# Patch embedding, windowed and anchor attention, and a top-2 expert layer

A Trainium2 kernel in raw Bass, and a series of changes to it. Each change is traced through the code, then its result is given.

Sixteen images are cut into patches, embedded and handled as six groups of up to 114 tokens, which move through a software pipeline written as a loop over `t` on PE, VectorE and ScalarE. PE does every transpose and product into eight PSUM banks `ps[0]` to `ps[7]`, each shared in turn by several stages. ScalarE and VectorE copy the banks out, apply the features, windows and normalisations, and route each token to two of eight experts; GpSimd and the DMA queues build and move rows. After the loop PE runs tiles of 128 routed tokens through the experts. Nothing is ordered implicitly between engines: each handover is a semaphore that a producer raises with `then_inc` and a consumer awaits with `wait_ge` at a given count.

## The inputs

The reference program's inputs, by name, type and shape:

~~~text
x: float32 [16, 3, 96, 96]
cls_tok: float32 [1, 1, 192]
L0_tok_W_emb: float32 [768, 192]
L0_tok_b_emb: float32 [192]
L0_tok_pos_embedding: float32 [1, 37, 192]
L0_tok_cls_token: float32 [1, 1, 192]
L0_attn_qkv_w: float32 [576, 192]
L0_attn_out_w: float32 [192, 192]
L0_attn_anchor_q: float32 [1, 12, 192]
L0_attn_w_local: float32 []
L0_attn_w_stride: float32 []
L0_attn_w_global: float32 []
L0_ffn_Wg: float32 [192, 8]
L0_ffn_W1: float32 [8, 192, 768]
L0_ffn_b1: float32 [8, 768]
L0_ffn_W2: float32 [8, 768, 192]
L0_ffn_b2: float32 [8, 192]
~~~

## The kernel

This version passes the check below. Parts that the changes do not touch are left out, as marked.

~~~python
from contextlib import ExitStack
import numpy as np
import concourse.bass as bass
from concourse import mybir
F32 = mybir.dt.float32
F32R = mybir.dt.float32r
I32 = mybir.dt.int32
U32 = mybir.dt.uint32
ALU = mybir.AluOpType
ACT = mybir.ActivationFunctionType
AX = mybir.AxisListType
IMAGES = 16
CH, SIDE, PATCH = 3, 96, 16
GRID = SIDE // PATCH
D = 192
SEQ = GRID * GRID + 2
TOK = IMAGES * SEQ
PER = 3
GTOK = PER * SEQ
GROUPS = -(-IMAGES // PER)
HALF = D // 2
HEADS, HD = 12, 16
HH = HEADS // 2
ANCH = 12
HA = HH * ANCH
WIN, STRIDE = 12, 3
KS = 4
KCH = CH * PATCH * PATCH // 128
E, DF = 8, 768
FCH = DF // 128
TOP = 2
SLOTS = 128
REGION = -(-TOK // SLOTS)
EXTRA = (TOP * TOK - 1) // SLOTS
TILES = E + EXTRA
EMPTY = E * REGION
ROW = D + 2
PASS = DF // 2
AHEAD = 4
WARM = 10
HEAD = 128
TAIL = D - HEAD
BIAS_LO = 96
END = BIAS_LO + 1
NS = 6
EPS_LN = 1e-5
EPS_DEN = 1e-6
ROWS = IMAGES * GRID
def group(g):
    n = min(PER, IMAGES - PER * g)
    return g * GTOK, n * SEQ, n
CONSTS = {
    "ident": (128, 128),
    "band": (GTOK + 1, GTOK),
    "blk": (HALF, HALF),
    "ablk": (HA, HALF),
    "vmask": (GTOK, 2 * PER),
    "strided": (GTOK, GTOK),
    "tri": (GTOK, E * E),
    "before": (GTOK, GTOK),
# ... lines 61 to 67 left out
OFF = {}
# ... lines 69 to 72 left out
CONST_COLS = _at
def constants():
    c = np.zeros((128, CONST_COLS), np.float32)
    def put(name, a):
        p, n = CONSTS[name]
        c[:p, OFF[name]:OFF[name] + n] = a.reshape(p, n)
# ... lines 79 to 103 left out
def build(nc, x, cls_tok, w_emb, b_emb, pos_emb, cls0, qkv_w, out_w, anchor_q, w_loc, w_str, w_glo,
          wg, w1, b1, w2, b2, consts, out):
    sent = nc.dram_tensor("sent", (EMPTY + 1, SLOTS, ROW), F32).ap()
    sums = nc.dram_tensor("sums", (TOK + SLOTS, D), F32).ap()
    halves = nc.dram_tensor("halves", (2, E, DF), F32).ap()
    with ExitStack() as ctx:
        def pool(stack):
            def sb(name, shape, dt=F32):
                return stack.enter_context(nc.sbuf_tensor(name, shape, dt))
            return sb
        def sem(name):
            return ctx.enter_context(nc.semaphore(name))
        ps = [ctx.enter_context(nc.psum_tensor(f"ps{i}", [128, 512], F32)) for i in range(8)]
# ... lines 117 to 122 left out
        epsv = sb("epsv", [GTOK, 1])
        ones = sb("ones", [GTOK, 128])
        lead = sb("lead", [1, 1])
        row = sb("row", [GTOK, GROUPS, TOP, ROW])
        blank = sb("blank", [SLOTS, ROW])
# ... lines 128 to 163 left out
        XW = PER * (GTOK + SEQ)
# ... lines 165 to 217 left out
        def const(name):
            p, n = CONSTS[name]
            return cst[:p, OFF[name]:OFF[name] + n]
# ... lines 221 to 300 left out
        dv_places = sem("dv_places")
        dv_both = sem("dv_both")
        dv_diff = sem("dv_diff")
        dv_row = sem("dv_row")
# ... lines 305 to 322 left out
        ac_v = sem("ac_v")
        ac_keys_turned = sem("ac_keys_turned")
        ac_local_queries = sem("ac_local_queries")
        ac_strided_queries = sem("ac_strided_queries")
# ... lines 327 to 349 left out
        def patches_of(wh, k):
            return xT[:, k, :].rearrange("p (b s) -> p b s", s=SEQ)[:, :, 2:SEQ].rearrange(
                "p b (i w) -> p w i b", w=GRID)[:, 3 * wh:3 * wh + 3]
        def patch_rows(c, wh):
            return xr[:, 3 * wh:3 * wh + 3, c * PATCH:(c + 1) * PATCH, :]
        def image_rows(c, wh):
            return ximg[:, c, :, 3 * PATCH * wh:3 * PATCH * (wh + 1)].rearrange("p y (w x) -> p w y x", x=PATCH)
        def load_rows(engine, c, i):
            engine.dma_start(ximg[i * IMAGES:(i + 1) * IMAGES, c].rearrange("p y w -> p (y w)"),
                             x.rearrange("b c (i y) w -> c i b (y w)", y=PATCH)[c, i]).then_inc(x_in[c], 16)
        def turned(u):
            return ps[u % 4][:, 0:3 * ROWS].rearrange("p (w i b) -> p w i b", w=3, b=IMAGES)
        def own_columns(g, kind, imgs):
            return qx[:, g % 2, kind].rearrange("p i (b x) -> p i b x", x=GTOK + SEQ)[:, :, 0:imgs, 0:SEQ]
        def xhat_bank(g):
            return ps[7] if g >= 4 else ps[g % 2]
        def by_image(bank, n, imgs):
            return bank.rearrange("p (i t) -> p i t", i=2)[:, :, 0:n].rearrange("p i (b s) -> p i b s", s=SEQ)
        w1lo = w1s[:].bitcast(F32R)
        def patches_over(engine):
            engine.wait_ge(pe_patch_turned, 2 * KCH)
        def turning_over(engine):
            engine.wait_ge(pe_weights_turned, 6)
            engine.wait_ge(pe_base, 1)
        def embedding_over(engine):
            engine.wait_ge(pe_embedded, GROUPS)
        def attention_over(engine):
            engine.wait_ge(pe_heads, GROUPS)
# ... lines 378 to 406 left out
            def load_w2(e):
                sp.dma_start(w2s[:, e], w2[e].rearrange("(k p) c -> p k c", p=128)).then_inc(w2_in, 16)
# ... lines 409 to 420 left out
            def repeat_high(e):
                sp.wait_ge(ac_w1_high, e + 1)
                sp.dma_start(w1hi[TAIL:128, e, 1, :].bitcast(F32), w1hi[0:TAIL, e, 1, :].bitcast(F32)).then_inc(dup_in, 16)
# ... lines 424 to 434 left out
            for j in range(NS):
                load_tile(j)
            for g in range(GROUPS):
                t0, n, _ = group(g)
                sp.wait_ge(dv_first, g + 1)
                sp.dma_start(sums[t0:t0 + n, :], first[0:n, g, :]).then_inc(sums_in, 16)
            for e in range(E - 2, E):
                repeat_high(e)
            sp.wait_ge(dv_tab, 1)
            for j in range(NS, TILES):
                sp.wait_ge(pe_tile_turned, j - NS + 1)
                sp.wait_ge(added, 16 * (j - NS + 1))
                load_tile(j)
            sp.wait_ge(added, 16 * TILES)
            flat = out.rearrange("b s d -> (b s) d")
            sp.dma_start(flat.rearrange("(q r) c -> q (r c)", q=IMAGES),
                         sums[0:TOK].rearrange("(q r) c -> q (r c)", q=IMAGES)).then_inc(out_done, 16)
            sp.wait_ge(out_done, 16)
        @block.tensor
        def _(pe):
            pe.wait_ge(dv_one, 1)
            for n in range(WARM):
                pe.matmul(ps[4][:, 0:128], ones[:], ones[:], start=True, stop=True)
            pe.wait_ge(ident_in, 16)
            def turn_patches(k):
                for wh in range(2):
                    u = 2 * k + wh
                    if wh:
                        pe.wait_ge(ac_patch_rows, k // 2 + 1)
                    else:
                        pe.wait_ge(dv_patch_rows, k // 2 + 1)
                    if u >= 4:
                        pe.wait_ge(ac_patches if wh else dv_patches, k - 1)
                    for w in range(3):
                        last = pe.transpose(ps[u % 4][:, w * ROWS:(w + 1) * ROWS],
                                            xr[:, 3 * wh + w, 8 * k:8 * k + 8, :].rearrange("p y x -> p (y x)"),
                                            ident[0:ROWS, 0:ROWS])
                    last.then_inc(pe_patch_turned, 1)
            def embed_part(g, k):
                t0, n, _ = group(g)
                ins = pe.matmul(ps[6 + g % 2][0:n, 0:D], xT[:, k, t0:t0 + n], wemb[:, k, :],
                                start=(k == 0), stop=(k == KCH - 1))
                if k == KCH - 1:
                    ins.then_inc(pe_embedded, 1)
            def first_parts(k):
                if k == 0:
                    pe.wait_ge(wemb_in, 16)
                    pe.wait_ge(dv_class_zero, 1)
                pe.wait_ge(dv_patches, k + 1)
                pe.wait_ge(ac_patches, k + 1)
                for g in range(2):
                    embed_part(g, k)
            for k in range(KCH):
                turn_patches(k)
                if k >= 2:
                    first_parts(k - 2)
            first_parts(KCH - 2)
            first_parts(KCH - 1)
            pe.wait_ge(consts_in, 16)
            pe.wait_ge(pos_in, 64)
            for k, part in enumerate((posa, posb)):
                last = pe.matmul(ps[5][0:GTOK, 0:D], const("repeat"), part[:], start=(k == 0), stop=(k == 1))
            last.then_inc(pe_base, 1)
            def turn_projections():
                pe.wait_ge(qkvw_in, 16)
                pe.wait_ge(ac_base, 1)
                for i in range(2):
                    for r3 in range(2):
                        for r in range(3):
                            last = pe.transpose(ps[2 + 2 * i + r3][0:HALF, r * HALF:(r + 1) * HALF],
                                                qkvw[:, 3 * r3 + r, i * HALF:(i + 1) * HALF], ident[0:HALF, 0:HALF])
                        last.then_inc(pe_weights_turned, 1)
            def turn_anchors():
                pe.wait_ge(outw_in, 16)
                pe.wait_ge(ac_weights, 3)
                for i in range(2):
                    for r in range(2):
# ... lines 512 to 516 left out
                for i in range(2):
                    anchors = aqT[:, i].rearrange("p h d -> p (h d)")
                    pe.transpose(ps[5][0:HALF, i * HA:(i + 1) * HA], anchors, ident[0:HA, 0:HA])
                    last = pe.matmul(ps[5][0:GTOK, 160 + i * HALF:160 + (i + 1) * HALF], ones[0:HA, 0:GTOK], anchors,
                                     start=True, stop=True)
                last.then_inc(pe_weights_turned, 1)
            def embed(g):
                pe.wait_ge(dv_embedded, g - 1)
                for k in range(KCH):
                    embed_part(g, k)
            def xhat_turn(g):
                t0, n, _ = group(g)
                pe.wait_ge(dv_xhat, g + 1)
                if g >= 4:
                    pe.wait_ge(dv_embedded, GROUPS)
                    pe.wait_ge(ac_xhat_turned, g)
                elif g >= 2:
                    pe.wait_ge(ac_xhat_turned, g - 1)
                for i in range(2):
                    last = pe.transpose(xhat_bank(g)[0:HALF, i * GTOK:i * GTOK + n],
                                        xn[0:n, g, i * HALF:(i + 1) * HALF], ident[0:n, 0:n])
                last.then_inc(pe_xhat_turned, 1)
            turn_projections()
            xhat_turn(0)
            def project_qkv(g):
                t0, n, _ = group(g)
                if g == 0:
                    pe.wait_ge(ac_weights, 4)
                pe.wait_ge(ac_xhat_turned, g + 1)
                if g >= 2:
                    pe.wait_ge(ac_strided_queries, g - 1)
                elif g == 1:
                    pe.wait_ge(dv_features, 1)
                if g >= 1:
                    pe.wait_ge(ac_keys_turned, g)
                for i in range(2):
                    last = pe.matmul(ps[2][0:n, 0:2 * D], xhT[:, i, t0:t0 + n], wT[:, i, 0:2 * D],
                                     start=(i == 0), stop=(i == 1))
                last.then_inc(pe_qk, 1)
                for i in range(2):
                    last = pe.matmul(ps[3][0:n, 0:D], xhT[:, i, t0:t0 + n], wT[:, i, 2 * D:3 * D],
                                     start=(i == 0), stop=(i == 1))
                last.then_inc(pe_v, 1)
            def project_out(g):
                t0, n, _ = group(g)
                pe.wait_ge(ac_heads, g + 1)
                pe.wait_ge(ac_from_anchors, min(g + 2, GROUPS))
                for i in range(2):
                    last = pe.matmul(ps[0][0:n, 0:D], oT[:, g % 2, i, 0:n], woT[:, i, :], start=(i == 0), stop=(i == 1))
                last.then_inc(pe_projected, 1)
            def outputs(g, i):
                t0, n, imgs = group(g)
                w = max(n, HALF)
                pe.wait_ge(dv_keys_values, 4 * g + 4)
                pe.wait_ge(dv_windows, 4 * g + 4)
                pe.wait_ge(gp_head_values, HH * (g + 1))
                pe.wait_ge(ac_from_anchors, g + 1)
                if g >= 1:
                    pe.wait_ge(ac_heads, g)
                else:
                    pe.wait_ge(ac_xhat_turned, GROUPS)
                o = ps[7][0:HALF, i * GTOK:i * GTOK + w]
                for hh in range(HH):
                    pe.matmul(o, vexp[0:n, g % 2, i * HH + hh, :], at[0:n, g % 2, i * HH + hh, 0:w],
                              start=(hh == 0), stop=False, skip_group_check=True)
                for kind in range(2):
                    for b in range(imgs):
                        last = pe.matmul(o, kvb[:, g % 2, i, kind * PER + b, :],
                                         qx[:, g % 2, kind, i, b * GTOK:b * GTOK + w],
                                         start=False, stop=(kind == 1 and b == imgs - 1), skip_group_check=True)
                if i == 1:
                    last.then_inc(pe_heads, 1)
            def key_sums(g):
                t0, n, _ = group(g)
                pe.wait_ge(dv_features, g + 1)
                if g >= 1:
                    pe.wait_ge(dv_key_sums, g)
                else:
                    pe.wait_ge(ac_weights, 6)
                pe.matmul(ps[4][0:n, 0:D], band[:, 0:n], ktok[:, g % KS, :], start=True, stop=True)
                pe.matmul(ps[4][0:n, D:2 * D], strided[0:n, 0:n], ktok[0:n, g % KS, :], start=True, stop=True).then_inc(pe_key_sums, 1)
            def turn_keys(g):
                t0, n, _ = group(g)
                pe.wait_ge(ac_v, g + 1)
                for i in range(2):
                    last = pe.transpose(ps[3][0:HALF, i * GTOK:i * GTOK + n], ktok[0:n, g % KS, i * HALF:(i + 1) * HALF],
                                        ident[0:n, 0:n])
                last.then_inc(pe_keys_turned, 1)
            def turn_queries(g):
                t0, n, imgs = group(g)
                pe.wait_ge(dv_queries, g + 1)
                pe.wait_ge(dv_features, min(g + 2, GROUPS))
                for kind in range(2):
                    for i in range(2):
                        c = (2 * kind + i) * GTOK
                        last = pe.transpose(ps[2][0:HALF, c:c + n], qsc[0:n, g % 2, kind, i * HALF:(i + 1) * HALF],
                                            ident[0:n, 0:n])
                last.then_inc(pe_queries_turned, 1)
                if g == 0:
                    pe.wait_ge(ac_xhat_turned, 4)
                if g >= 4:
                    pe.wait_ge(dv_logits, g - 3)
                for i in range(2):
                    last = pe.transpose(ps[1][0:HALF, i * GTOK:i * GTOK + n], qsc[0:n, g % 2, 2, i * HALF:(i + 1) * HALF],
                                        ident[0:n, 0:n])
                last.then_inc(pe_queries_turned, 1)
            def through_anchors(g):
                t0, n, imgs = group(g)
                pe.wait_ge(ac_global_queries, g + 1)
                pe.wait_ge(dv_image_sums, g + 1)
                if g == 0:
                    pe.wait_ge(ac_xhat_turned, 3)
                if g >= 1:
                    pe.wait_ge(ac_from_anchors, g)
                if g >= 2:
                    pe.wait_ge(dv_h2, g - 1)
                for i in range(2):
                    pe.matmul(ps[0][0:HA, i * GTOK:i * GTOK + n], aq[:, i, :], qgT[:, g % 2, i, 0:n],
                              start=True, stop=True)
                for i in range(2):
                    last = pe.matmul(ps[0][0:HA, 256 + i * PER:256 + i * PER + imgs], aq[:, i, :], ksum[:, g, i, 0:imgs],
                                     start=True, stop=True)
                last.then_inc(pe_on_anchors, 1)
            def keys_values(g, m):
                t0, n, imgs = group(g)
                i, kind = m // 2, m % 2
                pe.wait_ge(gp_masked_values, 2 * g + i + 1)
                if 4 * g + m >= 1:
                    pe.wait_ge(dv_keys_values, 4 * g + m)
                pe.matmul(ps[5][0:HALF, 0:imgs * HALF], ktok[0:n, g % KS, i * HALF:(i + 1) * HALF],
                          vm[0:n, g % 2, i, kind * PER:kind * PER + imgs, :],
                          start=True, stop=True).then_inc(pe_keys_values, 1)
            def scores(g, m):
                t0, n, _ = group(g)
                i = m // 2
                pe.wait_ge(ac_keys_turned, g + 1)
                pe.wait_ge(ac_local_queries, g + 1)
                if 4 * g + m >= 1:
                    pe.wait_ge(dv_windows, 4 * g + m)
                else:
                    pe.wait_ge(dv_embedded, GROUPS)
                pe.matmul(ps[6][0:n, 0:3 * n], kT[:, g % 3, i, 0:n],
                          qlb[:, g % 2, i, 3 * (m % 2):3 * (m % 2) + 3, 0:n],
                          start=True, stop=True).then_inc(pe_scores, 1)
            def from_anchors(g):
                t0, n, _ = group(g)
                pe.wait_ge(dv_anchored, 2 * (g + 1))
                for i in range(2):
                    last = pe.matmul(ps[0][0:HALF, i * GTOK:i * GTOK + n], aqT[:, i].rearrange("p h d -> p (h d)"),
                                     qas[:, g % 2, i, 0:n], start=True, stop=True)
                last.then_inc(pe_from_anchors, 1)
            def x2_turn(g):
                t0, n, _ = group(g)
                pe.wait_ge(dv_x2, g + 1)
                pe.wait_ge(ac_global_queries, min(g + 4, GROUPS))
                if g >= 1:
                    pe.wait_ge(dv_logits, g)
                for i in range(2):
                    last = pe.transpose(ps[1][0:HALF, i * GTOK:i * GTOK + n],
                                        row[0:n, g, 0, i * HALF:(i + 1) * HALF], ident[0:n, 0:n])
                last.then_inc(pe_x2_turned, 1)
            def logits(g):
                t0, n, _ = group(g)
                pe.wait_ge(ac_x2_turned, g + 1)
                for i in range(2):
                    last = pe.matmul(ps[1][0:n, 256:256 + E], x2T[:, g % 2, i, 0:n], wgs[:, i, :],
                                     start=(i == 0), stop=(i == 1))
                last.then_inc(pe_logits, 1)
            def places(g):
                t0, n, _ = group(g)
                pe.wait_ge(dv_both, 2 * g + 2)
                pe.wait_ge(dv_key_sums, GROUPS)
                if g >= 1:
                    pe.wait_ge(dv_places, g)
                pe.matmul(ps[4][0:n, 0:E], before[0:n, 0:n], both[0:n, g, :], start=True, stop=False)
                pe.matmul(ps[4][0:n, 0:E], ones[:, 0:n], run[:, g, :], start=False, stop=True).then_inc(pe_places, 1)
            def turn_combine(gs):
                pe.wait_ge(dv_combine, gs[-1] + 1)
                if gs[0] == 0:
                    pe.wait_ge(dv_keys_values, 4 * GROUPS)
                else:
                    pe.wait_ge(ac_combine_turned, 1)
                for g in gs:
                    n = group(g)[1]
                    last = pe.transpose(ps[5][0:E, (g - gs[0]) * GTOK:(g - gs[0]) * GTOK + n], comb[0:n, g, :], ident[0:n, 0:n])
                last.then_inc(pe_combine_turned, 1)
            def output_biases(gs):
                pe.wait_ge(ac_combine_turned, 1 if gs[0] == 0 else 2)
                if gs[0] == 0:
                    pe.wait_ge(dv_windows, 4 * GROUPS)
                    pe.wait_ge(ac_heads, GROUPS)
                else:
                    pe.wait_ge(dv_places, GROUPS)
                for g in gs:
                    t0, n, _ = group(g)
                    pe.matmul(ps[(6, 7, 4)[g // 2]][0:n, (g % 2) * 256:(g % 2) * 256 + D], cT[:, t0:t0 + n], b2s[:],
                              start=True, stop=True).then_inc(pe_out_bias, 1)
            for t in range(GROUPS + 5):
                if t == 3:
                    pe.wait_ge(wg_in, 32)
                if 0 <= t - 3 < GROUPS:
                    through_anchors(t - 3)
                for m in range(4):
                    if 0 <= t - 3 < GROUPS:
                        keys_values(t - 3, m)
                        scores(t - 3, m)
                    if m == 0 and 0 <= t - 1 < GROUPS:
                        key_sums(t - 1)
                        turn_keys(t - 1)
                    if m == 0 and 1 <= t < 4:
                        xhat_turn(t + 1)
                    if m == 1 and 0 <= t - 2 < GROUPS:
                        turn_queries(t - 2)
                    if m == 1 and t == 3:
                        xhat_turn(5)
                    if m < 2 and 0 <= t - 4 < GROUPS:
                        outputs(t - 4, m)
                    if m == 0 and t == GROUPS + 3:
                        x2_turn(GROUPS - 2)
                        places(GROUPS - 3)
                    if m == 2:
                        if 0 <= t - 3 < GROUPS:
                            from_anchors(t - 3)
                        if t - 5 == GROUPS - 1 or 0 <= t - 5 < GROUPS - 2:
                            x2_turn(t - 5)
                if 0 <= t - 5 < GROUPS:
                    logits(t - 5)
                if t - 5 == GROUPS - 1:
                    places(GROUPS - 2)
                    output_biases(range(4))
                if 0 <= t - 6 < GROUPS - 3:
                    places(t - 6)
                if 0 <= t - 4 < GROUPS:
                    project_out(t - 4)
                if t == GROUPS + 3:
                    turn_combine(range(4))
                if 1 <= t < GROUPS - 3:
                    embed(t + 3)
                if t < GROUPS:
                    project_qkv(t)
                if t == 0:
                    turn_anchors()
                    xhat_turn(1)
                    embed(2)
                    embed(3)
            places(GROUPS - 1)
            pe.matmul(ps[0][0:1, 0:E], ones[:, 0:1], run[:, GROUPS, :], start=True, stop=True).then_inc(pe_counts, 1)
            turn_combine(range(4, GROUPS))
            output_biases(range(4, GROUPS))
            def turn_tokens(j):
                pe.wait_ge(xs_in[j % NS], 32 * (j // NS + 1))
                if j >= 2:
                    pe.wait_ge(dv_x_low, j - 1)
                pe.transpose(ps[j % 2][:, 0:SLOTS], xs[:, j % NS, 0:HEAD], ident)
                pe.transpose(ps[j % 2][:, SLOTS:2 * SLOTS],
                             xs[:, j % NS, HEAD:D + TAIL],
                             ident).then_inc(pe_tile_turned, 1)
            def of_expert(weights, expert):
                return weights[:, bass.ds(expert, 1)].rearrange("p e f -> p (e f)")
            def hidden(j, expert):
                pe.wait_ge(ac_x_high, j + 1)
                pe.wait_ge(dv_x_low, j + 1)
                for c in range(2):
                    if j >= 1:
                        pe.wait_ge(dv_hidden if c else ac_hidden, j)
                    cols = slice(c * PASS, (c + 1) * PASS)
                    products = ((xhi[:, j % 2, 0, :], w1hi[:, :, 0, cols]),
                                (xlo[:, j % 2, :], w1hi[:, :, 0, cols]),
                                (xhi[:, j % 2, 0, :], w1lo[:, :, 0, cols]),
                                (xhi[:, j % 2, 1, :], w1hi[:, :, 1, cols]),
# ... lines 787 to 840 left out
        def _(ve):
            links = [0]
            def link(ins):
                links[0] += 1
                ins.then_inc(dv, 1)
                ve.wait_ge(dv, links[0])
            ve.memset(ones[:], 1.0).then_inc(dv_one, 1)
            ve.memset(posb[0:1, :], 0.0).then_inc(dv_posb_zero, 1)
            ve.memset(xT[:].rearrange("p k (b s) -> p k b s", s=SEQ)[:, :, :, 0:2], 0.0).then_inc(dv_class_zero, 1)
# ... lines 850 to 870 left out
            blend()
            def moments(g, n, src):
                link(ve.bn_stats(stats[0:n, g, :], src))
                ve.bn_aggr(mv[0:n, g, :], stats[0:n, g, :]).then_inc(dv_moments, 1)
            def normalise(g, n, src, dst, layer):
                ve.wait_ge(ac_root, GROUPS * layer + g + 1)
                link(ve.reciprocal(rstd[0:n, g:g + 1], rstd[0:n, g:g + 1]))
                return ve.tensor_scalar(dst, src, mv[0:n, g, 0:1], rstd[0:n, g:g + 1],
                                        ALU.subtract, ALU.mult)
            ve.wait_ge(ac_base, 1)
            def embedded(g):
                n = group(g)[1]
                ve.wait_ge(pe_embedded, g + 1)
                ve.tensor_tensor(h[0:n, g, :], ps[6 + g % 2][0:n, 0:D], hbase[0:n, :], ALU.add).then_inc(dv_embedded, 1)
                ve.wait_ge(dv_embedded, g + 1)
                moments(g, n, h[0:n, g, :])
            def xhat(g):
                n = group(g)[1]
                normalise(g, n, h[0:n, g, :], xn[0:n, g, :], 0).then_inc(dv_xhat, 1)
            embedded(0)
            xhat(0)
            embedded(1)
            xhat(1)
            def features(g):
                t0, n, _ = group(g)
                src = ps[2][0:n, 0:2 * D]
                ve.wait_ge(pe_qk, g + 1)
                if g >= 1:
                    ve.wait_ge(ac_exp, g)
                ve.tensor_scalar(qkmin[0:n, :], src, 0.0, None, ALU.min).then_inc(dv_min, 1)
                ve.wait_ge(ac_exp, g + 1)
                if g >= 2:
                    ve.wait_ge(dv_queries, g - 1)
                if g >= KS:
                    ve.wait_ge(pe_keys_values, 4 * (g - KS + 1))
                link(ve.scalar_tensor_tensor(qtok[0:n, g % 2, :], src[:, 0:D], 0.0, qkexp[0:n, 0:D], ALU.max, ALU.add))
                ve.scalar_tensor_tensor(ktok[0:n, g % KS, :], src[:, D:2 * D], 0.0, qkexp[0:n, D:2 * D],
                                        ALU.max, ALU.add).then_inc(dv_features, 1)
            def scaled_queries(g):
                t0, n, _ = group(g)
                ve.tensor_tensor(prod[0:n, 2, :], qtok[0:n, g % 2, :], aqs[0:n, :], ALU.mult).then_inc(dv, 1)
                links[0] += 1
# ... lines 913 to 926 left out
            def image_key_sums(g):
                t0, n, imgs = group(g)
                ve.wait_ge(ac_keys_turned, g + 1)
                ve.tensor_reduce(ksum[:, g, :, 0:imgs], kT[:, g % 3, :, 0:n].rearrange("p i (b s) -> p i b s", s=SEQ),
                                 AX.X, ALU.add).then_inc(dv_image_sums, 1)
# ... lines 932 to 953 left out
            def windows(g, m):
                t0, n, _ = group(g)
                ve.wait_ge(pe_scores, 4 * g + m + 1)
                ve.tensor_tensor(at[0:n, g % 2, 3 * m:3 * m + 3, 0:n],
                                 ps[6][0:n, 0:3 * n].rearrange("p (a s) -> p a s", a=3),
                                 band[0:n, 0:n].unsqueeze(1).broadcast_to([n, 3, n]), ALU.mult).then_inc(dv_windows, 1)
# ... lines 960 to 965 left out
            def tokens_out(g):
                n = group(g)[1]
                normalise(g, n, h[0:n, g, :], row[0:n, g, 0, 0:D], 1).then_inc(dv_x2, 1)
            def take_logits(g):
                n = group(g)[1]
                ve.wait_ge(pe_logits, g + 1)
                ve.tensor_copy(pair[0:n, g, 0, :], ps[1][0:n, 256:256 + E]).then_inc(dv_logits, 1)
            def take_places(g):
                n = group(g)[1]
                ve.wait_ge(pe_places, g + 1)
                ve.tensor_tensor(pair[0:n, g, 1, :], ps[4][0:n, 0:E], const("region")[0:n, :], ALU.add).then_inc(dv_places, 1)
            def route(g):
# ... lines 978 to 985 left out
                link(ve.tensor_reduce(rank[0:n], cmpb[0:n], AX.X, ALU.add))
                ve.tensor_scalar(both[0:n, g, :], rank[0:n], float(TOP), None, ALU.is_lt).then_inc(dv_both, 1)
                for k in range(TOP):
                    link(ve.tensor_scalar(sel[0:n, g, k, :], rank[0:n], float(k), None, ALU.is_equal))
                ve.wait_ge(dv_both, 2 * g + 1)
                ve.tensor_tensor(run[:, g + 1, :], run[:, g, :], both[:, g, :], ALU.add).then_inc(dv_both, 1)
                ve.wait_ge(dv_both, 2 * g + 2)
                link(ve.tensor_tensor(pick[0:n], sel[0:n, g], pair[0:n, g, 0:1, :].broadcast_to([n, TOP, E]), ALU.mult))
                link(ve.tensor_reduce(best[0:n, g, :], pick[0:n], AX.X, ALU.add))
# ... lines 995 to 1018 left out
            for t in range(GROUPS + 5):
# ... lines 1020 to 1024 left out
                for m in range(4):
# ... lines 1026 to 1028 left out
                    if m == 0:
# ... lines 1030 to 1033 left out
                        if 0 <= t - 5 < GROUPS - 2:
                            tokens_out(t - 5)
                    if m == (1 if t == 3 else 0) and 0 <= t - 1 < GROUPS:
                        scaled_queries(t - 1)
                        image_key_sums(t - 1)
                    if m == 1 and 0 <= t - 6 < GROUPS - 3:
                        route(t - 6)
                    if m == 1 and 0 <= t - 7 < GROUPS - 4:
                        send(t - 7)
                if t == GROUPS + 3:
# ... lines 1044 to 1061 left out
                if 1 <= t < GROUPS - 3:
                    embedded(t + 3)
                if t == 0:
                    embedded(2)
                if t < 3:
                    xhat(t + 2)
                if t == 0:
                    embedded(3)
            take_logits(GROUPS - 1)
            route(GROUPS - 1)
# ... lines 1072 to 1075 left out
            attention_over(ve)
            link(ve.tensor_scalar(xend[TAIL:BIAS_LO], ones[TAIL:BIAS_LO, 0:2].unsqueeze(2).broadcast_to([BIAS_LO - TAIL, 2, SLOTS]),
                                  0.0, None, ALU.mult))
            for r in (TAIL, BIAS_LO):
                link(ve.tensor_copy(xend[r:r + 1], ones[r:r + 1, 0:2].unsqueeze(2).broadcast_to([1, 2, SLOTS])))
            def weights_low(e):
                ve.wait_ge(ac_w1_high, e + 1)
                ve.tensor_tensor(w1lo[:, e, 0], w1s[:, e, 0], w1hi[:, e, 0].bitcast(F32), ALU.subtract)
                ve.tensor_tensor(w1lo[0:TAIL, e, 1], w1s[0:TAIL, e, 1], w1hi[0:TAIL, e, 1].bitcast(F32),
                                 ALU.subtract).then_inc(dv_w1_low, 1)
# ... lines 1086 to 1089 left out
            weights_low(1)
            count, start, end, rest = (tiles[:, k, :] for k in range(4))
            link(ve.tensor_tensor(full[:], counts[:].unsqueeze(2).broadcast_to([1, E, REGION - 1]),
                                  const("full").rearrange("p (e r) -> p e r", e=E), ALU.is_gt))
            link(ve.tensor_reduce(count, full[:], AX.X, ALU.add))
            link(ve.tensor_tensor(ge[:, 0, 0:E, :], count.unsqueeze(1).broadcast_to([1, E, E]),
                                  tri[0:1].rearrange("p (a b) -> p a b", a=E), ALU.mult))
            link(ve.tensor_reduce(start, ge[:, 0, 0:E, :], AX.X, ALU.add))
            link(ve.tensor_tensor(end, start, count, ALU.add))
            link(ve.tensor_scalar(rest, count, -1.0, float(REGION), ALU.mult, ALU.add))
            number = const("tile").rearrange("p (j e) -> p j e", e=E)
            link(ve.tensor_tensor(ge[:, 0], number, end.unsqueeze(1).broadcast_to([1, EXTRA, E]), ALU.is_ge))
# ... lines 1102 to 1134 left out
        @block.scalar
        def _(ac):
            ac.dma_start(cst[:, 0:128], consts[:, 0:128]).then_inc(ident_in, 16)
            for c in range(CH):
                for i in range(GRID):
                    if i % 3 == 2:
                        load_rows(ac, c, i)
            ac.wait_ge(dv_one, 1)
            ac.activation(lead[:], ones[0:1, 0:1], ACT.Exp)
            ac.wait_ge(dv_class_zero, 1)
            for c in range(CH):
                ac.wait_ge(x_in[c], 16 * GRID)
                ac.activation(patch_rows(c, 1), image_rows(c, 1), ACT.Copy).then_inc(ac_patch_rows, 1)
                for k in (2 * c, 2 * c + 1):
                    ac.wait_ge(pe_patch_turned, 2 * k + 2)
                    ac.activation(patches_of(1, k), turned(2 * k + 1), ACT.Copy).then_inc(ac_patches, 1)
            ac.wait_ge(dv_band_diff, 1)
            ac.activation(wv[:, 0:3], wvn[:, 0:3], ACT.Exp).then_inc(ac_band_exp, 1)
            ac.wait_ge(dv_anchors, 1)
            ac.activation(anc[2][:], anc[1][:], ACT.Exp).then_inc(ac_anchor_exp, 1)
            ac.activation(lead[:], ones[0:1, 0:1], ACT.Sqrt)
            ac.wait_ge(pe_base, 1)
            ac.activation(hbase[:], ps[5][0:GTOK, 0:D], ACT.Copy).then_inc(ac_base, 1)
            ac.wait_ge(dv_eps, 1)
            def root(g, layer):
                t0, n, _ = group(g)
                ac.wait_ge(dv_moments, GROUPS * layer + g + 1)
                ac.activation(rstd[0:n, g:g + 1], mv[0:n, g, 1:2], ACT.Sqrt, bias=epsv[0:n, :]).then_inc(ac_root, 1)
            def xhat_out(g):
                t0, n, _ = group(g)
                ac.wait_ge(pe_xhat_turned, g + 1)
                ac.activation(xhT[:, :, t0:t0 + n],
                              xhat_bank(g)[0:HALF, 0:2 * GTOK].rearrange("p (i t) -> p i t", i=2)[:, :, 0:n],
                              ACT.Copy).then_inc(ac_xhat_turned, 1)
            def weights_out(m):
                i, r3 = m // 2, m % 2
                ac.wait_ge(pe_weights_turned, m + 1)
                ac.activation(wT[:, i, 288 * r3:288 * (r3 + 1)], ps[2 + m][0:HALF, 0:288], ACT.Copy).then_inc(ac_weights, 1)
            weights_out(0)
            weights_out(1)
            root(0, 0)
            weights_out(2)
            weights_out(3)
            xhat_out(0)
            root(1, 0)
            ac.activation(lead[:], ones[0:1, 0:1], ACT.Exp)
            def anchors_out():
                ac.wait_ge(pe_weights_turned, 5)
                ac.activation(woT[:].rearrange("p i c -> p (i c)"), ps[4][0:HALF, 0:2 * D], ACT.Copy).then_inc(ac_weights, 1)
                ac.wait_ge(pe_weights_turned, 6)
                ac.activation(aqs[:], ps[5][0:GTOK, 160:160 + D], ACT.Copy).then_inc(ac_anchor_sum, 1)
                ac.activation(aq[:].rearrange("p i c -> p (i c)"), ps[5][0:HALF, 0:2 * HA], ACT.Copy).then_inc(ac_weights, 1)
            def heads_out(g):
                t0, n, _ = group(g)
                ac.wait_ge(pe_heads, g + 1)
                if g >= 2:
                    ac.wait_ge(pe_projected, g - 1)
                ac.activation(oT[:, g % 2, :, 0:n],
                              ps[7][0:HALF, 0:2 * GTOK].rearrange("p (i t) -> p i t", i=2)[:, :, 0:n], ACT.Copy).then_inc(ac_heads, 1)
            def spread(g):
                t0, n, imgs = group(g)
                ac.wait_ge(pe_queries_turned, 2 * g + 1)
                if g >= 2:
                    ac.wait_ge(pe_scores, 4 * (g - 1))
                turned_q = ps[2][0:HALF, 0:2 * GTOK].rearrange("p (i t) -> p i t", i=2)[:, :, 0:n]
                for hh in range(HH):
# ... lines 1201 to 1210 left out
            def weight(g):
                t0, n, _ = group(g)
                ac.wait_ge(dv_diff, g + 1)
                ac.activation(diff[0:n, g, 1:2], diff[0:n, g, 0:1], ACT.Exp).then_inc(ac_weight_exp, 1)
            def x2_out(g):
                t0, n, _ = group(g)
# ... lines 1217 to 1224 left out
            def combine_out(c):
                lo, hi = 4 * c * GTOK, (4 * GTOK, TOK)[c]
                ac.wait_ge(pe_combine_turned, c + 1)
                ac.activation(cT[:, lo:hi], ps[5][0:E, 0:hi - lo], ACT.Copy).then_inc(ac_combine_turned, 1)
            def weights_high(e):
                ac.activation(w1hi[:, e, 0], w1s[:, e, 0], ACT.Copy)
                ac.activation(w1hi[0:TAIL, e, 1], w1s[0:TAIL, e, 1], ACT.Copy).then_inc(ac_w1_high, 1)
            for t in range(GROUPS + 5):
                if 0 <= t - 1 < GROUPS:
# ... lines 1234 to 1237 left out
                    ac.activation(kT[:, (t - 1) % 3, :, 0:n],
                                  ps[3][0:HALF, 0:2 * GTOK].rearrange("p (i t) -> p i t", i=2)[:, :, 0:n], ACT.Copy).then_inc(ac_keys_turned, 1)
                if 1 <= t < 4:
                    xhat_out(t + 1)
# ... lines 1242 to 1250 left out
                if t == GROUPS + 3:
                    attention_over(ac)
                    ac.wait_ge(w1_in, 16 * E)
                    weights_high(0)
                    root(GROUPS - 1, 1)
                    x2_out(GROUPS - 1)
                    weight(GROUPS - 2)
# ... lines 1258 to 1269 left out
                if t < GROUPS:
                    t0, n, _ = group(t)
                    ac.wait_ge(dv_min, t + 1)
                    if t >= 1:
                        ac.wait_ge(dv_features, t)
                    ac.activation(qkexp[0:n, :], qkmin[0:n, :], ACT.Exp).then_inc(ac_exp, 1)
                    ac.wait_ge(pe_v, t + 1)
                    if t >= 3:
                        ac.wait_ge(gp_head_values, HH * (t - 2))
                    ac.activation(vtok[0:n, t % 3, :], ps[3][0:n, 0:D], ACT.Copy).then_inc(ac_v, 1)
                if t == 0:
                    anchors_out()
                    xhat_out(1)
                    root(2, 0)
                    turning_over(ac)
                if t + 3 < GROUPS:
                    root(t + 3, 0)
                if 0 <= t - 4 < GROUPS - 1:
                    root(t - 4, 1)
                if t >= GROUPS + 3:
                    weights_high(t - GROUPS - 2)
# ... lines 1291 to 1332 left out
            def link(ins, signal=gp):
                linked[id(signal)] = linked.get(id(signal), 0) + 1
                ins.then_inc(signal, 1)
                po.wait_ge(signal, linked[id(signal)])
# ... lines 1337 to 1350 left out
            def copy_row(g):
                n = group(g)[1]
                po.wait_ge(dv_x2, g + 1)
                link(po.tensor_copy(row[0:n, g, 1, 0:D], row[0:n, g, 0, 0:D]), gp_row)
# ... lines 1355 to 1396 left out
_INS = ["x", "cls_tok", "L0_tok_W_emb", "L0_tok_b_emb", "L0_tok_pos_embedding", "L0_tok_cls_token",
        "L0_attn_qkv_w", "L0_attn_out_w", "L0_attn_anchor_q", "L0_attn_w_local", "L0_attn_w_stride",
        "L0_attn_w_global", "L0_ffn_Wg", "L0_ffn_W1", "L0_ffn_b1", "L0_ffn_W2", "L0_ffn_b2"]
def kernel(**inputs):
# ... lines 1401 to 1404 left out
    for name in _INS:
        a = np.ascontiguousarray(inputs[name])
        arrays[f"in_{name}"] = a
        args.append(nc.dram_tensor(f"in_{name}", a.shape, mybir.dt.from_np(a.dtype), kind="ExternalInput").ap())
    arrays["in_constants"] = constants()
    args.append(nc.dram_tensor("in_constants", (128, CONST_COLS), F32, kind="ExternalInput").ap())
    args.append(nc.dram_tensor("out", (IMAGES, SEQ, D), F32, kind="ExternalOutput").ap())
# ... lines 1412 to 1415 left out
~~~

## The check

Each version is built for the chip and then run in the instruction-level simulator with its race detector on. The run must end, and the outputs must be finite and agree with the reference within bounds. A version can fail by a data race (a PSUM bank conflict among them), a semaphore race, a deadlock, NaN or inf, wrong values, a read of memory that it has not written, or a refusal by the build. The simulator fills memory that was never written with NaN and refuses most reads of bytes that still belong to an earlier tile.

## Change 1, to the kernel above

~~~diff
--- before.py
+++ after.py
@@ -37,7 +37,7 @@
 ROW = D + 2
 PASS = DF // 2
 AHEAD = 4
-WARM = 10
+WARM = 30
 HEAD = 128
 TAIL = D - HEAD
 BIAS_LO = 96
@@ -452,9 +452,11 @@
             sp.wait_ge(out_done, 16)
         @block.tensor
         def _(pe):
+            def hold_clock(bank, count):
+                for _ in range(count):
+                    pe.matmul(bank[:, 0:128], ones[:], ones[:], start=True, stop=True)
             pe.wait_ge(dv_one, 1)
-            for n in range(WARM):
-                pe.matmul(ps[4][:, 0:128], ones[:], ones[:], start=True, stop=True)
+            hold_clock(ps[4], WARM)
             pe.wait_ge(ident_in, 16)
             def turn_patches(k):
                 for wh in range(2):
@@ -486,8 +488,12 @@
                     embed_part(g, k)
             for k in range(KCH):
                 turn_patches(k)
+                if k == 1:
+                    hold_clock(ps[4], 10)
                 if k >= 2:
                     first_parts(k - 2)
+                if k == 3:
+                    hold_clock(ps[4], 4)
             first_parts(KCH - 2)
             first_parts(KCH - 1)
             pe.wait_ge(consts_in, 16)
@@ -537,7 +543,9 @@
                                         xn[0:n, g, i * HALF:(i + 1) * HALF], ident[0:n, 0:n])
                 last.then_inc(pe_xhat_turned, 1)
             turn_projections()
+            hold_clock(ps[1], 7)
             xhat_turn(0)
+            hold_clock(ps[1], 2)
             def project_qkv(g):
                 t0, n, _ = group(g)
                 if g == 0:
@@ -717,6 +725,10 @@
                 if 0 <= t - 3 < GROUPS:
                     through_anchors(t - 3)
                 for m in range(4):
+                    if t == GROUPS + 2:
+                        if m == 0:
+                            pe.wait_ge(ac_keys_turned, GROUPS)
+                        hold_clock(ps[3], 2)
                     if 0 <= t - 3 < GROUPS:
                         keys_values(t - 3, m)
                         scores(t - 3, m)
@@ -729,6 +741,8 @@
                         turn_queries(t - 2)
                     if m == 1 and t == 3:
                         xhat_turn(5)
+                    if m == 1 and 0 <= t - 6 < GROUPS - 3:
+                        places(t - 6)
                     if m < 2 and 0 <= t - 4 < GROUPS:
                         outputs(t - 4, m)
                     if m == 0 and t == GROUPS + 3:
@@ -742,6 +756,7 @@
                 if 0 <= t - 5 < GROUPS:
                     logits(t - 5)
                 if t - 5 == GROUPS - 1:
+                    hold_clock(ps[3], 3)
                     places(GROUPS - 2)
                     output_biases(range(4))
                 if 0 <= t - 6 < GROUPS - 3:
@@ -759,10 +774,13 @@
                     xhat_turn(1)
                     embed(2)
                     embed(3)
+            hold_clock(ps[3], 6)
             places(GROUPS - 1)
             pe.matmul(ps[0][0:1, 0:E], ones[:, 0:1], run[:, GROUPS, :], start=True, stop=True).then_inc(pe_counts, 1)
+            hold_clock(ps[3], 8)
             turn_combine(range(4, GROUPS))
             output_biases(range(4, GROUPS))
+            hold_clock(ps[3], 22)
             def turn_tokens(j):
                 pe.wait_ge(xs_in[j % NS], 32 * (j // NS + 1))
                 if j >= 2:
@@ -888,8 +906,8 @@
                 n = group(g)[1]
                 normalise(g, n, h[0:n, g, :], xn[0:n, g, :], 0).then_inc(dv_xhat, 1)
             embedded(0)
+            embedded(1)
             xhat(0)
-            embedded(1)
             xhat(1)
             def features(g):
                 t0, n, _ = group(g)
@@ -1152,7 +1170,6 @@
             ac.activation(wv[:, 0:3], wvn[:, 0:3], ACT.Exp).then_inc(ac_band_exp, 1)
             ac.wait_ge(dv_anchors, 1)
             ac.activation(anc[2][:], anc[1][:], ACT.Exp).then_inc(ac_anchor_exp, 1)
-            ac.activation(lead[:], ones[0:1, 0:1], ACT.Sqrt)
             ac.wait_ge(pe_base, 1)
             ac.activation(hbase[:], ps[5][0:GTOK, 0:D], ACT.Copy).then_inc(ac_base, 1)
             ac.wait_ge(dv_eps, 1)
@@ -1166,18 +1183,13 @@
                 ac.activation(xhT[:, :, t0:t0 + n],
                               xhat_bank(g)[0:HALF, 0:2 * GTOK].rearrange("p (i t) -> p i t", i=2)[:, :, 0:n],
                               ACT.Copy).then_inc(ac_xhat_turned, 1)
-            def weights_out(m):
+            root(0, 0)
+            root(1, 0)
+            for m in range(4):
                 i, r3 = m // 2, m % 2
                 ac.wait_ge(pe_weights_turned, m + 1)
                 ac.activation(wT[:, i, 288 * r3:288 * (r3 + 1)], ps[2 + m][0:HALF, 0:288], ACT.Copy).then_inc(ac_weights, 1)
-            weights_out(0)
-            weights_out(1)
-            root(0, 0)
-            weights_out(2)
-            weights_out(3)
             xhat_out(0)
-            root(1, 0)
-            ac.activation(lead[:], ones[0:1, 0:1], ACT.Exp)
             def anchors_out():
                 ac.wait_ge(pe_weights_turned, 5)
                 ac.activation(woT[:].rearrange("p i c -> p (i c)"), ps[4][0:HALF, 0:2 * D], ACT.Copy).then_inc(ac_weights, 1)
~~~

The change adds clock-holding matmuls through `hold_clock`, puts a call of `places(t - 6)` at `m == 1`, moves `embedded(1)` and the first `root` calls earlier, and drops two `lead` activations. Two things are to be checked: whether every `hold_clock` bank has been read out before it is overwritten, and whether `places` raises `pe_places` exactly once per group, as `take_places` counts it.

The early holds write `ps[4]`, first read by the `wT` copy at m = 2, after `turn_projections` has rewritten it. The last patches in `ps[1]` are u = 9; `first_parts(5)` waits for `ac_patches` at 6, past that copy. For `ps[3]`, `pe.wait_ge(ac_keys_turned, GROUPS)` covers the sixth `kT` copy. The held banks are free.

The diff calls `places(t - 6)` at m == 1 for t = 6, 7, 8 and keeps the call under `if 0 <= t - 6 < GROUPS - 3:` in the same trips. `pe_places` therefore stands at 2 after t = 6, 4 after t = 7 and 6 after t = 8. The count is loose from group 1 on; `take_places(3)` waits for 4, which the repeat of `places(1)` supplies.

`places(3)` comes at t = 9 as the seventh increment. It waits for `dv_places` at 3, so once `take_places(2)` is done, PE may write `ps[4]` while `take_places(3)` reads it. The Trainium skill, "PSUM — Partial Sum Buffer", says such a bank collision is not arbitrated.

Verdict: it fails with a data race.

Result: the version failed with a data race.

~~~text
PsumBankConflict: PSUM bank conflict (core 0): DVE READ(ps4) and the earlier PE WRITE(ps4) both use PSUM bank 4, partitions 0-31, and nothing orders them: the earlier instruction is PE instruction #505 and engine DVE is only synchronized with PE instructions through #493. Two engines may not access one 2048-byte PSUM bank within the same 32-partition quadrant at the same time, reads included and whether or not their bytes overlap (here partitions 0-113 on PE and 0-113 on DVE): the bank is one single-ported RAM per partition and the hardware does not arbitrate. On trn2 the NEFF runs to completion and NRT reports TRAINIUM_NC_ERROR_TYPE_PSUM_COLLISION (NRT_EXEC_COMPLETED_WITH_ERR, code 1004), a colliding read can return corrupted data and a colliding Activation or DVE write is mostly dropped; measured for every pairing of a PE write, an Activation read or write and a DVE read or write in one block, clean across quadrants and across banks. Order the two with a semaphore wait, or put them on different banks. (neuron-cc's scheduler fences such pairs, in a pass concourse does not run; Tile serializes the accesses to each PSUM bank.)
[cut]
~~~

## Change 2, to the kernel above

~~~diff
--- before.py
+++ after.py
@@ -37,7 +37,7 @@
 ROW = D + 2
 PASS = DF // 2
 AHEAD = 4
-WARM = 10
+WARM = 30
 HEAD = 128
 TAIL = D - HEAD
 BIAS_LO = 96
@@ -452,9 +452,11 @@
             sp.wait_ge(out_done, 16)
         @block.tensor
         def _(pe):
+            def hold_clock(bank, count):
+                for _ in range(count):
+                    pe.matmul(bank[:, 0:128], ones[:], ones[:], start=True, stop=True)
             pe.wait_ge(dv_one, 1)
-            for n in range(WARM):
-                pe.matmul(ps[4][:, 0:128], ones[:], ones[:], start=True, stop=True)
+            hold_clock(ps[4], WARM)
             pe.wait_ge(ident_in, 16)
             def turn_patches(k):
                 for wh in range(2):
@@ -486,8 +488,12 @@
                     embed_part(g, k)
             for k in range(KCH):
                 turn_patches(k)
+                if k == 1:
+                    hold_clock(ps[4], 10)
                 if k >= 2:
                     first_parts(k - 2)
+                if k == 3:
+                    hold_clock(ps[4], 4)
             first_parts(KCH - 2)
             first_parts(KCH - 1)
             pe.wait_ge(consts_in, 16)
@@ -537,7 +543,9 @@
                                         xn[0:n, g, i * HALF:(i + 1) * HALF], ident[0:n, 0:n])
                 last.then_inc(pe_xhat_turned, 1)
             turn_projections()
+            hold_clock(ps[6], 7)
             xhat_turn(0)
+            hold_clock(ps[6], 2)
             def project_qkv(g):
                 t0, n, _ = group(g)
                 if g == 0:
@@ -717,9 +725,17 @@
                 if 0 <= t - 3 < GROUPS:
                     through_anchors(t - 3)
                 for m in range(4):
+                    if t == 3 and m == 2:
+                        hold_clock(ps[4], 6)
+                    if t == GROUPS + 2:
+                        if m == 0:
+                            pe.wait_ge(ac_keys_turned, GROUPS)
+                        hold_clock(ps[3], 2)
                     if 0 <= t - 3 < GROUPS:
                         keys_values(t - 3, m)
                         scores(t - 3, m)
+                    if m == 0 and t == 2:
+                        hold_clock(ps[5], 4)
                     if m == 0 and 0 <= t - 1 < GROUPS:
                         key_sums(t - 1)
                         turn_keys(t - 1)
@@ -729,11 +745,16 @@
                         turn_queries(t - 2)
                     if m == 1 and t == 3:
                         xhat_turn(5)
+                    if m == 0 and t == GROUPS + 3:
+                        hold_clock(ps[3], 2)
                     if m < 2 and 0 <= t - 4 < GROUPS:
                         outputs(t - 4, m)
                     if m == 0 and t == GROUPS + 3:
                         x2_turn(GROUPS - 2)
+                        hold_clock(ps[3], 2)
                         places(GROUPS - 3)
+                    if m == 2 and t == GROUPS + 4:
+                        hold_clock(ps[3], 7)
                     if m == 2:
                         if 0 <= t - 3 < GROUPS:
                             from_anchors(t - 3)
@@ -742,6 +763,7 @@
                 if 0 <= t - 5 < GROUPS:
                     logits(t - 5)
                 if t - 5 == GROUPS - 1:
+                    hold_clock(ps[3], 3)
                     places(GROUPS - 2)
                     output_biases(range(4))
                 if 0 <= t - 6 < GROUPS - 3:
@@ -759,10 +781,13 @@
                     xhat_turn(1)
                     embed(2)
                     embed(3)
+            hold_clock(ps[3], 6)
             places(GROUPS - 1)
             pe.matmul(ps[0][0:1, 0:E], ones[:, 0:1], run[:, GROUPS, :], start=True, stop=True).then_inc(pe_counts, 1)
+            hold_clock(ps[3], 8)
             turn_combine(range(4, GROUPS))
             output_biases(range(4, GROUPS))
+            hold_clock(ps[3], 22)
             def turn_tokens(j):
                 pe.wait_ge(xs_in[j % NS], 32 * (j // NS + 1))
                 if j >= 2:
@@ -888,8 +913,8 @@
                 n = group(g)[1]
                 normalise(g, n, h[0:n, g, :], xn[0:n, g, :], 0).then_inc(dv_xhat, 1)
             embedded(0)
+            embedded(1)
             xhat(0)
-            embedded(1)
             xhat(1)
             def features(g):
                 t0, n, _ = group(g)
@@ -1152,7 +1177,6 @@
             ac.activation(wv[:, 0:3], wvn[:, 0:3], ACT.Exp).then_inc(ac_band_exp, 1)
             ac.wait_ge(dv_anchors, 1)
             ac.activation(anc[2][:], anc[1][:], ACT.Exp).then_inc(ac_anchor_exp, 1)
-            ac.activation(lead[:], ones[0:1, 0:1], ACT.Sqrt)
             ac.wait_ge(pe_base, 1)
             ac.activation(hbase[:], ps[5][0:GTOK, 0:D], ACT.Copy).then_inc(ac_base, 1)
             ac.wait_ge(dv_eps, 1)
@@ -1166,18 +1190,13 @@
                 ac.activation(xhT[:, :, t0:t0 + n],
                               xhat_bank(g)[0:HALF, 0:2 * GTOK].rearrange("p (i t) -> p i t", i=2)[:, :, 0:n],
                               ACT.Copy).then_inc(ac_xhat_turned, 1)
-            def weights_out(m):
+            root(0, 0)
+            root(1, 0)
+            for m in range(4):
                 i, r3 = m // 2, m % 2
                 ac.wait_ge(pe_weights_turned, m + 1)
                 ac.activation(wT[:, i, 288 * r3:288 * (r3 + 1)], ps[2 + m][0:HALF, 0:288], ACT.Copy).then_inc(ac_weights, 1)
-            weights_out(0)
-            weights_out(1)
-            root(0, 0)
-            weights_out(2)
-            weights_out(3)
             xhat_out(0)
-            root(1, 0)
-            ac.activation(lead[:], ones[0:1, 0:1], ACT.Exp)
             def anchors_out():
                 ac.wait_ge(pe_weights_turned, 5)
                 ac.activation(woT[:].rearrange("p i c -> p (i c)"), ps[4][0:HALF, 0:2 * D], ACT.Copy).then_inc(ac_weights, 1)
~~~

The change adds clock-holding matmuls through `hold_clock` into `ps[3]` to `ps[6]`, moves `embedded(1)` and the first `root` calls earlier, and drops two `lead` activations. Two things are to be checked: whether `embedded(0)` has read `ps[6]` before the first `hold_clock(ps[6], 7)` matmul, and whether the sums of `key_sums(2)` have left `ps[4]` before `hold_clock(ps[4], 6)`.

`embed_part(0, k)` builds group 0 in `ps[6]`, and its last matmul raises `pe_embedded` to 1. VectorE passes `ve.wait_ge(ac_base, 1)` and then reads `ps[6][0:n, 0:D]` in `embedded(0)`. On PE, `turn_projections` waits for `qkvw_in` and for the same `ac_base` at 1, puts 12 transposes into `ps[2]` to `ps[5]`, and `hold_clock(ps[6], 7)` follows with no wait of its own.

One increment of `ac_base` thus releases both engines, and PE does not wait for `dv_embedded` before the hold. The hold writes columns 0 to 127 on all 128 partitions of the bank that VectorE reads on 114. The two collide in one bank and quadrant, or `h` takes `hbase` plus 114.0 in those columns.

`key_sums(2)` fills `ps[4]` at t = 3, m == 0, and `key_sums(3)` would wait for `dv_key_sums` at 3 before rewriting it. After `key_sums(2)`, no call up to `hold_clock(ps[4], 6)` at m == 2 waits on `dv_key_sums`. No printed wait closes this second risk, which is reached later because the loop follows the `ps[6]` holds on PE.

Verdict: it fails with a data race.

Result: the version failed with a data race.

~~~text
PsumBankConflict: PSUM bank conflict (core 0): DVE READ(ps6) and the earlier PE WRITE(ps6) both use PSUM bank 6, partitions 0-31, and nothing orders them: the earlier instruction is PE instruction #109 and engine DVE is only synchronized with PE instructions through #94. Two engines may not access one 2048-byte PSUM bank within the same 32-partition quadrant at the same time, reads included and whether or not their bytes overlap (here partitions 0-127 on PE and 0-113 on DVE): the bank is one single-ported RAM per partition and the hardware does not arbitrate. On trn2 the NEFF runs to completion and NRT reports TRAINIUM_NC_ERROR_TYPE_PSUM_COLLISION (NRT_EXEC_COMPLETED_WITH_ERR, code 1004), a colliding read can return corrupted data and a colliding Activation or DVE write is mostly dropped; measured for every pairing of a PE write, an Activation read or write and a DVE read or write in one block, clean across quadrants and across banks. Order the two with a semaphore wait, or put them on different banks. (neuron-cc's scheduler fences such pairs, in a pass concourse does not run; Tile serializes the accesses to each PSUM bank.)
[cut]
~~~

## Change 3, to the kernel above

~~~diff
--- before.py
+++ after.py
@@ -37,7 +37,7 @@
 ROW = D + 2
 PASS = DF // 2
 AHEAD = 4
-WARM = 10
+WARM = 30
 HEAD = 128
 TAIL = D - HEAD
 BIAS_LO = 96
@@ -452,9 +452,11 @@
             sp.wait_ge(out_done, 16)
         @block.tensor
         def _(pe):
+            def hold_clock(bank, count):
+                for _ in range(count):
+                    pe.matmul(bank[:, 0:128], ones[:], ones[:], start=True, stop=True)
             pe.wait_ge(dv_one, 1)
-            for n in range(WARM):
-                pe.matmul(ps[4][:, 0:128], ones[:], ones[:], start=True, stop=True)
+            hold_clock(ps[4], WARM)
             pe.wait_ge(ident_in, 16)
             def turn_patches(k):
                 for wh in range(2):
@@ -486,8 +488,12 @@
                     embed_part(g, k)
             for k in range(KCH):
                 turn_patches(k)
+                if k == 1:
+                    hold_clock(ps[4], 10)
                 if k >= 2:
                     first_parts(k - 2)
+                if k == 3:
+                    hold_clock(ps[4], 4)
             first_parts(KCH - 2)
             first_parts(KCH - 1)
             pe.wait_ge(consts_in, 16)
@@ -537,7 +543,9 @@
                                         xn[0:n, g, i * HALF:(i + 1) * HALF], ident[0:n, 0:n])
                 last.then_inc(pe_xhat_turned, 1)
             turn_projections()
+            hold_clock(ps[1], 7)
             xhat_turn(0)
+            hold_clock(ps[1], 2)
             def project_qkv(g):
                 t0, n, _ = group(g)
                 if g == 0:
@@ -717,9 +725,15 @@
                 if 0 <= t - 3 < GROUPS:
                     through_anchors(t - 3)
                 for m in range(4):
+                    if t == GROUPS + 2:
+                        if m == 0:
+                            pe.wait_ge(ac_keys_turned, GROUPS)
+                        hold_clock(ps[3], 2)
                     if 0 <= t - 3 < GROUPS:
                         keys_values(t - 3, m)
                         scores(t - 3, m)
+                    if m == 0 and t == 2:
+                        hold_clock(ps[5], 4)
                     if m == 0 and 0 <= t - 1 < GROUPS:
                         key_sums(t - 1)
                         turn_keys(t - 1)
@@ -729,11 +743,16 @@
                         turn_queries(t - 2)
                     if m == 1 and t == 3:
                         xhat_turn(5)
+                    if m == 0 and t == GROUPS + 3:
+                        hold_clock(ps[3], 2)
                     if m < 2 and 0 <= t - 4 < GROUPS:
                         outputs(t - 4, m)
                     if m == 0 and t == GROUPS + 3:
                         x2_turn(GROUPS - 2)
+                        hold_clock(ps[3], 2)
                         places(GROUPS - 3)
+                    if m == 2 and t == GROUPS + 4:
+                        hold_clock(ps[3], 7)
                     if m == 2:
                         if 0 <= t - 3 < GROUPS:
                             from_anchors(t - 3)
@@ -742,6 +761,7 @@
                 if 0 <= t - 5 < GROUPS:
                     logits(t - 5)
                 if t - 5 == GROUPS - 1:
+                    hold_clock(ps[3], 3)
                     places(GROUPS - 2)
                     output_biases(range(4))
                 if 0 <= t - 6 < GROUPS - 3:
@@ -759,10 +779,13 @@
                     xhat_turn(1)
                     embed(2)
                     embed(3)
+            hold_clock(ps[3], 6)
             places(GROUPS - 1)
             pe.matmul(ps[0][0:1, 0:E], ones[:, 0:1], run[:, GROUPS, :], start=True, stop=True).then_inc(pe_counts, 1)
+            hold_clock(ps[3], 8)
             turn_combine(range(4, GROUPS))
             output_biases(range(4, GROUPS))
+            hold_clock(ps[3], 22)
             def turn_tokens(j):
                 pe.wait_ge(xs_in[j % NS], 32 * (j // NS + 1))
                 if j >= 2:
@@ -888,8 +911,8 @@
                 n = group(g)[1]
                 normalise(g, n, h[0:n, g, :], xn[0:n, g, :], 0).then_inc(dv_xhat, 1)
             embedded(0)
+            embedded(1)
             xhat(0)
-            embedded(1)
             xhat(1)
             def features(g):
                 t0, n, _ = group(g)
@@ -1152,7 +1175,6 @@
             ac.activation(wv[:, 0:3], wvn[:, 0:3], ACT.Exp).then_inc(ac_band_exp, 1)
             ac.wait_ge(dv_anchors, 1)
             ac.activation(anc[2][:], anc[1][:], ACT.Exp).then_inc(ac_anchor_exp, 1)
-            ac.activation(lead[:], ones[0:1, 0:1], ACT.Sqrt)
             ac.wait_ge(pe_base, 1)
             ac.activation(hbase[:], ps[5][0:GTOK, 0:D], ACT.Copy).then_inc(ac_base, 1)
             ac.wait_ge(dv_eps, 1)
@@ -1166,18 +1188,13 @@
                 ac.activation(xhT[:, :, t0:t0 + n],
                               xhat_bank(g)[0:HALF, 0:2 * GTOK].rearrange("p (i t) -> p i t", i=2)[:, :, 0:n],
                               ACT.Copy).then_inc(ac_xhat_turned, 1)
-            def weights_out(m):
+            root(0, 0)
+            root(1, 0)
+            for m in range(4):
                 i, r3 = m // 2, m % 2
                 ac.wait_ge(pe_weights_turned, m + 1)
                 ac.activation(wT[:, i, 288 * r3:288 * (r3 + 1)], ps[2 + m][0:HALF, 0:288], ACT.Copy).then_inc(ac_weights, 1)
-            weights_out(0)
-            weights_out(1)
-            root(0, 0)
-            weights_out(2)
-            weights_out(3)
             xhat_out(0)
-            root(1, 0)
-            ac.activation(lead[:], ones[0:1, 0:1], ACT.Exp)
             def anchors_out():
                 ac.wait_ge(pe_weights_turned, 5)
                 ac.activation(woT[:].rearrange("p i c -> p (i c)"), ps[4][0:HALF, 0:2 * D], ACT.Copy).then_inc(ac_weights, 1)
~~~

The change adds clock-holding matmuls through `hold_clock` into `ps[1]`, `ps[3]`, `ps[4]` and `ps[5]`, moves `embedded(1)` and the first `root` calls earlier, and drops two `lead` activations. Two things are to be checked: whether `anchors_out` has finished reading `ps[5]` before `hold_clock(ps[5], 4)` at `t == 2`, and whether `ps[1]` holds no unread result at both `hold_clock` calls around `xhat_turn(0)`.

`anchors_out` reads `ps[5]` twice: into `aqs`, and then into `aq`, which raises `ac_weights` to 6 after four `wT` copies and `woT`. At t = 1 PE runs `key_sums(0)`, whose `else` branch is `pe.wait_ge(ac_weights, 6)`. The Trainium skill, "PSUM — Partial Sum Buffer", states that ScalarE's queue is strict FIFO and that matmuls complete in program order. Both reads therefore precede `hold_clock(ps[5], 4)` at t = 2, and `keys_values(0, 0)` overwrites the bank only at t = 3.

`turned(u)` uses `ps[u % 4]`, so u = 1, 5 and 9 land in `ps[1]`. The last, k = 4, is copied out as the fifth `ac_patches`, and `first_parts(5)` waits for 6 before `turn_projections` starts. `xhat_turn(0)` writes `ps[0]`, so neither hold meets an unread result in `ps[1]`. The next result there is that of `xhat_turn(1)`, and `xhat_out(1)` waits for `pe_xhat_turned` at 2.

The `ps[3]` holds all follow `pe.wait_ge(ac_keys_turned, GROUPS)` at t = 8, past the sixth and last `kT` copy. The `ps[4]` holds come before `turn_projections` rewrites that bank, which the `wT` copy at m = 2 is the first to read. The two early roots wait for `dv_moments` at 1 and 2, which `embedded(0)` and `embedded(1)` raise after `ac_base` and `pe_embedded` without any root, so the new order forms no cycle.

Verdict: it passes the check.

Result: the version passed the check.

## Change 4, to the kernel above

~~~diff
--- before.py
+++ after.py
@@ -888,8 +888,8 @@
                 n = group(g)[1]
                 normalise(g, n, h[0:n, g, :], xn[0:n, g, :], 0).then_inc(dv_xhat, 1)
             embedded(0)
+            embedded(1)
             xhat(0)
-            embedded(1)
             xhat(1)
             def features(g):
                 t0, n, _ = group(g)
@@ -1152,7 +1152,6 @@
             ac.activation(wv[:, 0:3], wvn[:, 0:3], ACT.Exp).then_inc(ac_band_exp, 1)
             ac.wait_ge(dv_anchors, 1)
             ac.activation(anc[2][:], anc[1][:], ACT.Exp).then_inc(ac_anchor_exp, 1)
-            ac.activation(lead[:], ones[0:1, 0:1], ACT.Sqrt)
             ac.wait_ge(pe_base, 1)
             ac.activation(hbase[:], ps[5][0:GTOK, 0:D], ACT.Copy).then_inc(ac_base, 1)
             ac.wait_ge(dv_eps, 1)
@@ -1166,18 +1165,13 @@
                 ac.activation(xhT[:, :, t0:t0 + n],
                               xhat_bank(g)[0:HALF, 0:2 * GTOK].rearrange("p (i t) -> p i t", i=2)[:, :, 0:n],
                               ACT.Copy).then_inc(ac_xhat_turned, 1)
-            def weights_out(m):
+            root(0, 0)
+            root(1, 0)
+            for m in range(4):
                 i, r3 = m // 2, m % 2
                 ac.wait_ge(pe_weights_turned, m + 1)
                 ac.activation(wT[:, i, 288 * r3:288 * (r3 + 1)], ps[2 + m][0:HALF, 0:288], ACT.Copy).then_inc(ac_weights, 1)
-            weights_out(0)
-            weights_out(1)
-            root(0, 0)
-            weights_out(2)
-            weights_out(3)
             xhat_out(0)
-            root(1, 0)
-            ac.activation(lead[:], ones[0:1, 0:1], ACT.Exp)
             def anchors_out():
                 ac.wait_ge(pe_weights_turned, 5)
                 ac.activation(woT[:].rearrange("p i c -> p (i c)"), ps[4][0:HALF, 0:2 * D], ACT.Copy).then_inc(ac_weights, 1)
~~~

The change runs `embedded(1)` before `xhat(0)`, runs `root(0, 0)` and `root(1, 0)` before the four `wT` copies, and drops the `lead` activations with Sqrt and Exp. Two things are to be checked: whether the waits among `root`, `xhat`, `embedded` and `turn_projections` form no cycle in the new order, and whether nothing later depends on the dropped writes of `lead`.

`first_parts(5)` raises `pe_embedded` to 2 before PE issues the matmul that raises `pe_base`; ScalarE then copies `hbase` and raises `ac_base`. From other engines `embedded(0)` and `embedded(1)` need only `ac_base` and `pe_embedded` at 1 and 2, and they raise `dv_moments` to 2. `root(0, 0)` and `root(1, 0)` wait for 1 and 2, so they finish without `xhat`. `xhat(0)` waits for `ac_root` at 1.

`turn_projections` waits for `qkvw_in` and `ac_base`, so `pe_weights_turned` reaches 4 without any root. `xhat_turn(0)` waits for `dv_xhat` at 1 and precedes `xhat_out(0)`. Each wait points to something already issued or free to run, so there is no cycle. The roots write separate columns `rstd[0:n, g:g + 1]`.

The two dropped activations write `lead` and carry no `then_inc`, so no count changes, and the first `lead` activation with Exp still fills the tile. They only fixed when a table is fetched: the Trainium skill, "ScalarE: Activation LUTs", says a compiler pass puts a load before every activation that needs one.

Verdict: it passes the check.

Result: the version passed the check.
